# A change to a kernel

A Trainium2 kernel in Tile. Each change is traced through the code before it is run; then its result is given, and at the end why.

## The inputs

From the reference program:

~~~python
kernel_name = 'mk_pixart_seq_d1_seqx_r4_8f379d'
~~~

The reference program's inputs, by name, type and shape:

~~~text
x: float32 [8, 512, 256]
cond_1024: float32 [8, 256]
ctx_1024: float32 [8, 64, 256]
L0_xcond_ln_gamma: float32 [256]
L0_xcond_ln_beta: float32 [256]
L0_xcond_Wq: float32 [256, 256]
L0_xcond_Wk: float32 [256, 256]
L0_xcond_Wv: float32 [256, 256]
L0_xcond_router_W: float32 [768, 3]
L0_xcond_router_b: float32 [3]
L0_xcond_e_w1: float32 [3, 768, 512]
L0_xcond_e_b1: float32 [3, 512]
L0_xcond_e_w2: float32 [3, 512, 256]
L0_xcond_e_b2: float32 [3, 256]
L0_xcond_gate_w1: float32 [768, 256]
L0_xcond_gate_b1: float32 [256]
L0_xcond_gate_w2: float32 [256, 256]
L0_xcond_gate_b2: float32 [256]
L0_xcond_out_w: float32 [256, 256]
L0_xcond_out_b: float32 [256]
~~~

## The kernel

This version passes the check below. Parts that the changes do not touch are left out, as marked.

~~~python
from contextlib import ExitStack
import concourse.bass as bass
import concourse.tile as tile
from concourse import mybir
from concourse.masks import make_identity
from concourse._compat import with_exitstack
F32 = mybir.dt.float32
AF = mybir.ActivationFunctionType
ALU = mybir.AluOpType
AX = mybir.AxisListType
PSUM = bass.MemoryType.PSUM
@with_exitstack
# ... lines 13 to 36 left out
):
    nc = tc.nc
    P = 128
    B, T, H = x.shape
    CT = context.shape[1]
    E, C3, RH = e_w1.shape
    KH = H // P
    NT = T // P
    RC = RH // P
    NE = E * RC
    NCH = NE + H // P
    G0 = E * RH
    R0 = G0 + H
    ED = E - 1
    NP = B // 2
    LN_EPS = 1e-5
    SCALE = float(H) ** -0.5
    const = ctx.enter_context(tc.tile_pool(name="const", bufs=1))
    dram = ctx.enter_context(tc.tile_pool(name="dram", bufs=2, space=bass.MemoryType.DRAM))
    setup = ctx.enter_context(tc.tile_pool(name="setup", bufs=2))
    xpool = ctx.enter_context(tc.tile_pool(name="xpool", bufs=2))
    npool = ctx.enter_context(tc.tile_pool(name="npool", bufs=2))
    work = ctx.enter_context(tc.tile_pool(name="work", bufs=2))
# ... lines 60 to 73 left out
    def h_tile(i, name):
        return hpool.tile([P, E, RC, T], F32, tag=f"h{i}", name=name)
    ident = const.tile([P, P], F32, tag="ident", name="ident")
    eps_t = const.tile([P, 1], F32, tag="eps_t", name="eps_t")
    warm_t = const.tile([P, 1], F32, tag="warm_t", name="warm_t")
    behind_t = const.tile([P, 1], F32, tag="behind_t", name="behind_t")
# ... lines 80 to 84 left out
    TB = 32
    NH = T // 2
    NJ = NH // TB
# ... lines 88 to 102 left out
    def load_x_blocks(b):
        S["xb", b] = xpool.tile([P, KH, T], F32, tag="xb", name=f"xb_{b}")
# ... lines 105 to 139 left out
    NR = NE + 5 * KH + E * KH
    late_rows = []
    r = 0
    for src, n in (
# ... lines 144 to 152 left out
    ):
        if src.shape[0] == B or NE < r < NE + 3 * KH:
            late_rows.append((rows[r : r + n, :], src))
        else:
            nc.gpsimd.dma_start(rows[r : r + n, :], src)
# ... lines 158 to 162 left out
    rb_c = const.tile([ED, 2], F32, tag="rb_c", name="rb_c")
# ... lines 164 to 166 left out
    rwd = const.tile([P, 3 * KH, ED], F32, tag="rwd", name="rwd")
    w1 = const.tile([P, 2 * KH, R0 + ED], F32, tag="w1", name="w1")
    ws = const.tile([P, 3, R0 // (2 * P), P], F32, tag="ws", name="ws")
    S1, S2, S4 = range(3)
    def load_first(g, part):
        src, n = (e_w1[g], RH) if g < E else (gate_w1, H)
        lo = part * KH
        for k in range(KH) if g in (1, 2) and not part else (slice(0, KH),):
            nc.sync.dma_start(
                w1[:, lo : lo + KH, g * RH : g * RH + n][:, k],
                rows_of(src[part * H : (part + 1) * H, :])[:, k],
            )
    def load_anchor(g):
        src = e_w1[g] if g < E else gate_w1
        nc.sync.dma_start(wa[g], rows_of(src[anchor, :]))
    def combine(a, sums, add):
        (a11, a12), (a21, a22) = a
        s1, s2, s4 = sums
# ... lines 185 to 188 left out
    def combine_gate():
        combine(
            [[gw2_sb[:, k, i * P : (i + 1) * P] for k in range(2)] for i in range(2)],
            [gw2s[:, s, :] for s in (S1, S2, S4)],
            nc.gpsimd.tensor_tensor,
        )
    def combine_weights(g):
        n = RH if g < E else H
        qs = slice(g * RH // (2 * P), (g * RH + n) // (2 * P))
        a = w1[:, :KH, g * RH : g * RH + n].rearrange("p k (q i c) -> p k q i c", i=2, c=P)
        combine(
            [[a[:, k, :, i, :] for k in range(2)] for i in range(2)],
            [ws[:, s, qs, :] for s in (S1, S2, S4)],
            nc.gpsimd.tensor_tensor,
        )
    cols = const.tile([P, NR], F32, tag="cols", name="cols")
    b1_c = cols[:, :NCH]
    gamma_c = cols[:, NCH : NCH + KH]
    beta_c = cols[:, NCH + KH : NCH + 2 * KH]
    gb2_c = cols[:, NCH + 2 * KH : NCH + 3 * KH]
    ob_c = cols[:, NCH + 3 * KH : NCH + 4 * KH]
    b2_c = cols[:, NCH + 4 * KH :].rearrange("p (e k) -> p e k", k=KH)
    QB = 32
    condT = const.tile([P, KH, QB], F32, tag="condT", name="condT")
    nc.gpsimd.memset(condT, 0.0)
    vT = const.tile([P, KH, B * CT], F32, tag="vT", name="vT")
    mr = const.tile([P, KH, B, CT], F32, tag="mr", name="mr")
# ... lines 216 to 218 left out
    nc.gpsimd.tensor_copy(w1[:, KH:, R0:], rwd[:, KH : 2 * KH, :])
    for m in range(KH):
        nc.gpsimd.tensor_copy(mr[:, m, :, 0], rwd[:, m, 0:1].to_broadcast([P, B]))
# ... lines 222 to 224 left out
    gg = const.tile([P, H], F32, tag="gg", name="gg")
# ... lines 226 to 232 left out
    def small_transposes():
        pt = bank(2, "pt_rows")
        nc.tensor.transpose(pt[:, :P], rows, ident)
        nc.vector.tensor_copy(cols, pt[:, :NR])
# ... lines 237 to 251 left out
    def transpose_weights(dst, w_sb, i, name):
# ... lines 253 to 258 left out
        nc.scalar.copy(dst.rearrange("p k n -> p (k n)"), pt)
# ... lines 260 to 290 left out
    def keep_keys(m):
        first = m0[:, m * B : (m + 1) * B]
        nc.vector.tensor_tensor(
            mr[:, m, :, 1:], ps_m[m][:, :, 1:], first.unsqueeze(2).to_broadcast([P, B, CT - 1]), ALU.subtract
        )
    rbias = const.tile([P, NP, ED], F32, tag="rbias", name="rbias")
# ... lines 297 to 299 left out
    def router_anchor():
# ... lines 301 to 310 left out
        dst = rrow.rearrange("e (i j) -> e j i", i=2)
        src = ps[:ED, :B].rearrange("e (j i) -> e j i", i=2)
        nc.scalar.activation(dst, src, AF.Identity, bias=rb_c[:, 0:1])
# ... lines 314 to 330 left out
    def store_router_rows(j):
        S["vrd", j] = dram.tile([2, ED, CT], F32, tag="vrd", name=f"vrd_{j}")
        for i in range(2):
            (nc.sync if j else nc.gpsimd).dma_start(
                S["vrd", j][i].rearrange("e c -> c e"), S["vw", j][row_half(i), R0:]
            )
    def spread_router_rows(j):
        vrd = S.pop(("vrd", j))
        S["vr", j] = work.tile([P, ED, 2, TB], F32, tag="vr", name=f"vr_{j}", bufs=1)
# ... lines 340 to 344 left out
    abias = const.tile([P, NCH, B], F32, tag="abias", name="abias")
    ar = {}
    def turned(ps, rows_of_k, weights, first):
        for k in range(KH):
            w = weights[:, k, :].rearrange("p (c i f) -> p i c f", i=P // QB, f=QB)
            for i in range(P // QB):
                dst = ps[i * QB : (i + 1) * QB, first : first + weights.shape[2] // (P // QB)]
                nc.tensor.matmul(
                    dst.rearrange("p (c f) -> p c f", f=QB), rows_of_k[:, k, :], w[:, i, :, :],
                    start=(k == 0), stop=(k == KH - 1),
                )
    def anchor_rows(g):
        ps = bank(3, "ps_ar_e")[:, : KH * QB]
        turned(ps, condT, wa[g], 0)
        ar[g] = setup.tile([P, KH * QB], F32, tag="ar", name="ar_e", bufs=1)
        nc.vector.transpose(ar[g], ps)
    def late_anchors():
        ps = bank(7, "ps_ar")
        for g in range(E):
            turned(ps, condT, wa[g], g * P)
        turned(ps, b2T, ow_sb, E * P)
        blocks = work.tile([P, KH, T], F32, tag="xg", name="ar_blocks", bufs=1)[:, 0, :]
# ... lines 367 to 380 left out
    w2o = const.tile([P, NE, H], F32, tag="w2o", name="w2o")
    w2s = const.tile([P, 3, NE // 2, P], F32, tag="w2s", name="w2s")
    HC = P // 2
    wsub = const.tile([P, 2, 3, E, HC], F32, tag="wsub", name="wsub")
    b2o = const.tile([P, KH, E], F32, tag="b2o", name="b2o")
    b2T = const.tile([P, KH, QB], F32, tag="b2T", name="b2T")
    nc.gpsimd.memset(b2T, 0.0)
    ow_sb = const.tile([P, KH, H], F32, tag="ow_sb", name="ow_sb")
    gw2_sb = const.tile([P, KH, H], F32, tag="gw2_sb", name="gw2_sb")
    gw2s = const.tile([P, 3, P], F32, tag="gw2s", name="gw2s")
    w2 = {}
    def load_blocks(dst, src, halved=0):
        for k, plane in enumerate(dst):
            for i in range(P // TB):
                lo = k * P + i * TB
                n = NH if k * (P // TB) + i < halved else T
                for t in range(0, T, n):
                    nc.sync.dma_start(
                        plane[i * TB : (i + 1) * TB, t : t + n].rearrange("r (j c) -> r j c", c=TB),
                        src[t : t + n, lo : lo + TB].rearrange("(j r) c -> r j c", r=TB),
# ... lines 401 to 412 left out
    def transpose_second(u):
        e, i = u // 2, 2 * (u % 2)
        if u == 0:
            w2["T"] = [
                work.tile([P, T], F32, tag="r22", name="w2T_0", bufs=1),
                work.tile([P, 2, NJ, TB], F32, tag="w", name="w2T_1", bufs=1).rearrange(
# ... lines 419 to 421 left out
        for k in range(KH):
            nc.vector.transpose(
                w2["T"][u % 2][:, k * H : (k + 1) * H], w2[e][k][:, i * P : (i + 2) * P]
            )
    def second_layer(u):
        e, i = u // 2, 2 * (u % 2)
        ps = bank((4, 6, 7, 3)[u % 4], f"ps_w2o_{u}")
        for d in range(2):
            for k in range(KH):
                c = k * H + d * P
                nc.tensor.matmul(
                    ps[:, d * H : (d + 1) * H], w2["T"][u % 2][:, c : c + P], ow_sb[:, k, :],
# ... lines 434 to 439 left out
        if u == 2 * E - 1:
            for p in SPLIT:
                combine_sub(p)
    SPLIT = (2, 4)
# ... lines 444 to 446 left out
        add = nc.gpsimd.tensor_tensor
# ... lines 448 to 463 left out
    def sub_sums(p):
        return [wsub[:, SPLIT.index(p), s] for s in (S1, S2, S4)]
# ... lines 466 to 470 left out
    def sub_temps(j):
        def pieces(flat):
            return [by_e(flat[:, n * E * NH : (n + 1) * E * NH]) for n in range(2)]
        if j == JS:
# ... lines 475 to 480 left out
        held = work.tile([P, 2 * ED * T], F32, tag="pb", name=f"sub_{j}", bufs=1)
# ... lines 482 to 484 left out
    def sub_step(j, p, n):
        (b11, b12), (b21, b22) = sub_blocks(j, p)
        t1, t2 = S["sub", j][p]
        dst, src = {0: (t1, b12), 1: (t1, b11), 5: (t2, b22), 2: (t2, t1), 3: (b12, b22), 4: (b21, t2)}[n]
        if n in (0, 5):
            nc.sync.dma_start(dst, src)
        else:
            nc.gpsimd.dma_start(dst, src, accum_op=ALU.add)
    def sub_operands(j, p, n):
        (a11, a12), (a21, a22) = sub_weights(p)
        s1, s2, s4 = sub_sums(p)
        (b11, b12), (b21, b22) = sub_blocks(j, p)
        t1, t2 = S["sub", j][p]
        return {
            1: (a11, b11), 2: (a12, b21), 3: (s4, b22), 4: (a22, b21),
            5: (s1, t1), 6: (s2, t2), 7: (a21, b12),
        }[n]
    def combine_second(e):
        a = w2o[:, e * RC : (e + 1) * RC, :].rearrange("p (q k) (i c) -> p q k i c", k=2, i=2)
        combine(
            [[a[:, :, k, i, :] for k in range(2)] for i in range(2)],
            [w2s[:, s, e * RC // 2 : (e + 1) * RC // 2, :] for s in (S1, S2, S4)],
# ... lines 507 to 512 left out
                b2o[:, i, 1:], b2o[:, i, 1:], b2o[:, i, 0:1], None, ALU.subtract
            )
        nc.vector.tensor_tensor(b2o[:, :, 0], b2o[:, :, 0], ob_c, ALU.add)
    S = {}
    def statistics(b, t0, t1):
        j, i = b // 2, b % 2
        if b % 2 == 0 and t0 == 0:
            S["mv", j] = work.tile([P, 2, NT, nc.vector.BN_AGGR_DIM], F32, tag="mv", name=f"mv_{j}")
            S["sd", j] = work.tile([P, 2, NT], F32, tag="sd", name=f"sd_{j}")
        for t in range(t0, t1):
            st = work.tile([P, nc.vector.BN_STATS_DIM], F32, tag="st", name=f"st_{b}_{t}")
            nc.vector.bn_stats(st, x_sb[b][:, t, :])
            nc.vector.bn_aggr(S["mv", j][:, i, t, :], st)
    def deviation(j, i):
        nc.scalar.activation(S["sd", j][:, i, :], S["mv", j][:, i, :, 1], AF.Sqrt, bias=eps_t)
    def normalize(b, t0=0, t1=NT):
        mv, sd = (S[n, b // 2][:, b % 2] for n in ("mv", "sd"))
        if t0 == 0:
            S["rstd", b] = work.tile([P, NT], F32, tag="rstd", name=f"rstd_{b}")
            nc.vector.reciprocal(S["rstd", b], sd)
        rstd = S["rstd", b]
        xn = x_sb[b]
        for t in range(t0, t1):
            nc.vector.tensor_scalar(
# ... lines 537 to 543 stand in the diff
            )
        else:
            nc.scalar.activation(
                dst, src, AF.Identity, bias=beta_c[:, k : k + 1], scale=gamma_c[:, k : k + 1]
            )
    def transpose_x(b):
        S["nxT", b] = npool.tile([P, KH, T], F32, tag="nxT", name=f"nxT_{b}")
        for k in range(KH):
            pt = misc(f"pt_x_{b}_{k}")
            for t in range(NT):
                nc.tensor.transpose(
                    pt[:, t * P : (t + 1) * P], S["xn", b][:, t, k * P : (k + 1) * P], ident
                )
            scale_x(S["nxT", b][:, k, :], k, pt, b > k)
    def logits(j):
        if ("lg", j) not in S:
            S["lg", j] = work.tile([P, E, NJ], F32, tag="lg", name=f"lg_{j}")
            nc.gpsimd.memset(S["lg", j][:, 0, :], 0.0)
        return S["lg", j]
    def router_part(b, t0=0, t1=NT):
        j, a = b // 2, b % 2
        lg = logits(j)
        junk = work.tile([P, H], F32, tag="pv", name=f"junk_{b}", bufs=1)
        sums = lg[:, 2, a * NT : (a + 1) * NT]
        if j == 0:
            if t0 == 0:
                S["ls", b] = work.tile([P, NT], F32, tag="ls", name=f"ls_{b}")
            sums = S["ls", b]
        for t in range(t0, t1):
            nc.vector.scalar_tensor_tensor(
                junk, S["xn", b][:, t, :], 1.0, gg, ALU.mult, ALU.mult, accum_out=sums[:, t : t + 1]
            )
        if j == 0 and t1 == NT:
            for h in range(2):
                for q in range(NT):
                    nc.gpsimd.tensor_copy(
                        lg[side(a, h), 2, q::NT], sums[q * TB : (q + 1) * TB, 2 * h : 2 * h + 2]
                    )
    def store_x(b):
        j, a = b // 2, b % 2
        if a == 0:
            S["xd", j] = dram.tile([2, T, H], F32, tag="xd", name=f"xd_{j}")
        for i, h in SIDES:
            nc.sync.dma_start(tile_rows(S["xd", j][i], a, h), S["xn", b][side(i, h), :, :])
    def regroup_x(b):
        xg = work.tile([P, KH, T], F32, tag="xg", name=f"xg_{b}", bufs=1)
        load_blocks([xg[:, k, :] for k in range(KH)], S["xd", b // 2][b % 2])
        S["xg", b] = xg
    def transpose_blocks(b):
        xg = S.pop(("xg", b))
        nxT = npool.tile([P, KH, T], F32, tag="nxT", name=f"nxT_{b}")
# ... lines 595 to 601 stand in the diff
            S["T", j] = work.tile([P, 3, T], F32, tag="T", name=f"T_{j}", bufs=1)
        t1, t2, t4 = (S["T", j][:, i, :] for i in range(3))
        t3 = b12
# ... lines 605 to 610 stand in the diff
            for k in range(KH):
                for i, h in SIDES:
                    nc.tensor.matmul(
                        ps[side(i, h), g * NH : (g + 1) * NH],
                        mr[:, k, 2 * j + i, g * TB : (g + 1) * TB],
                        S["nxT", 2 * j + i][:, k, h * NH : (h + 1) * NH],
                        start=(k == 0),
                        stop=(k == KH - 1),
                    )
        S["ps_s", j] = ps
    def exponents(j):
        ps = S.pop(("ps_s", j))
        w = work.tile([P, 2, NJ, TB], F32, tag="w", name=f"w_{j}", bufs=1)
        S["w", j] = w
        tokens = w.rearrange("p g j c -> p j g c")
        nc.vector.transpose(w.rearrange("p g j c -> p (g j c)"), ps)
        (nc.scalar.copy if j else nc.vector.tensor_copy)(logits(j)[:, 1, :], w[:, 0, :, 0])
        nc.vector.memset(w[:, 0, :, 0], 0.0)
        mx = work.tile([P, NJ], F32, tag="mx", name=f"mx_{j}")
        nc.vector.tensor_reduce(mx, tokens, AX.XY, ALU.max)
        sm = work.tile([P, NJ], F32, tag="sm", name=f"sm_{j}")
        S["sm", j] = sm
        if j == 0:
            nc.vector.tensor_tensor(w, w, by_token(mx), ALU.subtract)
            nc.scalar.activation(w, w, AF.Exp, scale=SCALE)
            return
        nmx = work.tile([P, NJ], F32, tag="nmx", name=f"nmx_{j}")
        nc.vector.tensor_scalar_mul(nmx, mx, -SCALE)
        for t in range(NJ):
            nc.scalar.activation(
                w[:, :, t, :], w[:, :, t, :], AF.Exp, bias=nmx[:, t : t + 1], scale=SCALE,
# ... lines 642 to 649 left out
    def softmax(j):
        w, sm = S["w", j], S.pop(("sm", j))
        rs = work.tile([P, NJ], F32, tag="rs", name=f"rs_{j}")
        nc.vector.reciprocal(rs, sm)
        nc.vector.tensor_tensor(w, w, by_token(rs), ALU.mult)
    def turn_weights(j):
        wT, w = work.tile([P, T], F32, tag="wT", name=f"wT_{j}", bufs=1), S["w", j]
# ... lines 657 to 663 left out
    def evidence_logits(j):
        w, vr = S["w", j], S["vr", j]
        S["le", j] = le = work.tile([P, ED, NJ], F32, tag="le", name=f"le_{j}")
        for e in range(ED):
            pv = work.tile([P, 2, NJ, TB], F32, tag="pv", name=f"pv_{j}_{e}", bufs=1)
# ... lines 669 to 674 left out
    def router_logits(j):
# ... lines 676 to 680 left out
        mx = work.tile([P, NJ], F32, tag="rmx", name=f"rmx_{j}")
# ... lines 682 to 685 left out
    def router_exp(j):
        S["ex", j] = work.tile([P, E, NJ], F32, tag="ex", name=f"ex_{j}")
        nc.scalar.activation(S["ex", j], S.pop(("lg", j)), AF.Exp)
    pr = const.tile([P, TB], F32, tag="pr", name="pr")
    nc.gpsimd.memset(pr, 0.0)
    def router(j):
        ex = S.pop(("ex", j))
        sm = work.tile([P, NJ], F32, tag="rsm", name=f"rsm_{j}")
        nc.vector.tensor_reduce(sm, ex.rearrange("p e j -> p j e"), AX.X, ALU.add)
        rs = work.tile([P, NJ], F32, tag="rrs", name=f"rrs_{j}")
# ... lines 696 to 700 left out
    def spread_probabilities(j):
        n = E * NJ
        prT = work.tile([P, TB], F32, tag="prT", name=f"prT_{j}", bufs=1)
        nc.vector.transpose(prT, pr)
        pd = dram.tile([len(SIDES), E * NH], F32, tag="pd", name=f"pd_{j}")
        for q, (i, h) in enumerate(SIDES):
# ... lines 707 to 709 left out
        first = [work.tile([P, T], F32, tag=f"r1{i + 1}", name=f"pb0_{j}_{i}", bufs=1) for i in range(2)]
        rest = work.tile([P, 2, 2, ED, NH], F32, tag="pb", name=f"pb_{j}", bufs=1)
        for i in range(2):
            nc.gpsimd.dma_start(by_side(first[i]), pd[2 * i : 2 * i + 2, :NH].partition_broadcast(P))
# ... lines 714 to 718 left out
        S["pb", j] = first, rest
    def probabilities(j, i, e):
        first, rest = S["pb", j]
        return rest[:, i, :, e - 1, :] if e else by_side(first[i])
    def by_side(flat):
        return flat.rearrange("p (h t) -> p h t", h=2)
    def value_weights(j, g, copy=nc.scalar.copy, whole=True):
        if ("vw", j) not in S and j > JS:
            S["vw", j] = w1[:, KH, :]
        elif ("vw", j) not in S:
            S["vw", j] = work.tile([P, R0 + ED], F32, tag="vw", name=f"vw_{j}", bufs=1)
        n0, n1 = (g * RH, (g + 1) * RH) if g < E else (G0, R0 + ED)
        vw = S["vw", j][:, n0:n1]
        ps = misc(f"ps_vw_{j}_{g}")[:, : n1 - n0]
        for k in range(KH):
            nc.tensor.matmul(
                ps,
                vT[:, k, j * 2 * CT : (j + 1) * 2 * CT],
                w1[:, KH + k, n0:n1],
# ... lines 738 to 743 left out
    def value_differences(j, g):
        odd = (w1[:, KH, :] if j > JS else S["vw", j])[CT:, g * RH : (g + 1) * RH]
        odd = odd.rearrange("p (q i c) -> p q i c", i=2, c=P)
        nc.vector.tensor_tensor(odd[:, :, 0, :], odd[:, :, 0, :], odd[:, :, 1, :], ALU.subtract)
    JS = NP - 2
    late_v = {}
    def block_rows(n):
        ctx_of = [slice((JS + i) * 2 * CT, (JS + i + 1) * 2 * CT) for i in range(2)]
        v = [[vT[:, k, ctx_of[i]] for k in range(KH)] for i in range(2)]
        free = [vT[:, k, i * P : (i + 1) * P] for k in range(KH) for i in range(2)]
        if n is None:
            (a11, a12), (a21, a22) = v
            s1, s2, s4, s3 = free
            for dst, p, m, op in (
                (s1, a21, a22, ALU.add), (s2, s1, a11, ALU.subtract),
                (s3, a11, a21, ALU.subtract), (s4, a12, s2, ALU.subtract),
            ):
                nc.vector.tensor_tensor(dst, p, m, op)
# ... lines 762 to 765 left out
    def block_columns(part):
        if part not in late_v:
            if part == 0:
                c0, n = 0, RH
                t4 = const.tile([P, RH], F32, tag="late_t4", name="late_t4")
                ts = ow_sb.rearrange("p k n -> p (k n)"), mr[:, :, : B // 2, :], t4
            else:
                c0, n = 2 * RH, RH // 2
                ts = ow_sb[:, 0, :], ow_sb[:, 1, :], mr[:, 0, : B // 2, :].rearrange("p b c -> p (b c)")
            w = [
                [w1[:, KH + k, c0 + i * n : c0 + (i + 1) * n] for i in range(2)] for k in range(KH)
            ]
            late_v[part] = w, ts
# ... lines 779 to 781 left out
    def late_difference(part, n):
        ((b11, b12), (b21, b22)), ts = block_columns(part)
        t1, t2, t4 = (t.rearrange("p k b c -> p k (b c)") if len(t.shape) > 3 else t for t in ts)
        dst, p, m = ((t1, b12, b11), (t2, b22, t1), (b12, b22, b12), (t4, b21, t2))[n]
        wide = next((a for a in (dst, p, m) if len(a.shape) > 2), dst)
        nc.vector.tensor_tensor(like(dst, wide) if len(dst.shape) == 2 else dst,
                                *(like(a, wide) if len(a.shape) == 2 else a for a in (p, m)), ALU.subtract)
    def late_product(part, n, ps, start=False):
        ((b11, b12), (b21, b22)), ts = block_columns(part)
        t1, t2, t4 = (t.rearrange("p k b c -> p k (b c)") if len(t.shape) > 3 else t for t in ts)
        rhs = {1: b11, 2: b21, 3: b22, 4: t4, 5: t1, 6: t2, 7: b12}[n]
        product(like(ps, rhs), block_rows(n), rhs, start)
    def late_homes(part):
        (c0, n) = (0, RH) if part == 0 else (2 * RH, RH // 2)
        first, second = S["vw", JS], w1[:, KH, :]
        return [a[:, c0 + i * n : c0 + (i + 1) * n] for a in (first, second) for i in range(2)]
    def late_values(part, banks):
        n = RH if part == 0 else RH // 2
        u, y, z = (bank(i, f"ps_late_{m}")[:, :n] for i, m in zip(banks, "uyz"))
        def plus(dst, ps):
            nc.vector.tensor_tensor(dst, dst, ps, ALU.add)
        def first():
# ... lines 804 to 817 left out
        def fourth():
# ... lines 819 to 822 left out
            for g in (0, 1) if part == 0 else (2,):
                value_differences(JS, g)
        return first, second, third, fourth
    GROUPS = (NE // 2, *range(NE // 2))
    U, Z, Y = {}, {}, {}
# ... lines 828 to 830 left out
    def half_product(ps, lhsT, rhs, half, start, ts):
        prior_half, prior = last_half.get(ps.name, (half, None))
        if prior_half == half or start:
            ins = product(ps[:, ts], lhsT, rhs, start)
        else:
# ... lines 836 to 844 left out
            ins = product(ps[:, ts], lhsT, rhs, start)
# ... lines 846 to 854 left out
    def silu(j, n, i, d, src=None):
        c = 2 * GROUPS[n] + d
        h = chunk(n, i, d)
        nc.scalar.activation(
            h, h if src is None else src, AF.Silu, bias=abias[:, c, 2 * j + i : 2 * j + i + 1]
# ... lines 860 to 874 left out
    def nx_operands(j, n, which):
        q = GROUPS[n]
        c = 2 * q
        A, Bx, T_ = S["nxT", 2 * j], S["nxT", 2 * j + 1], S["T", j]
        def a(k, d):
            return w1[:, k, (c + d) * P : (c + d + 1) * P]
        dst, lhsT, rhs = {
            1: (U, a(0, 0), A[:, 0, :]),
            2: (Y, a(1, 0), A[:, 1, :]),
            3: (Z, ws[:, S4, q, :], Bx[:, 1, :]),
            4: (U, a(1, 1), T_[:, 2, :]),
            5: (Z, ws[:, S1, q, :], T_[:, 0, :]),
            6: (U, ws[:, S2, q, :], T_[:, 1, :]),
            7: (U, a(0, 1), Bx[:, 0, :]),
        }[which]
        return dst.get(n), lhsT, rhs
    def nx_product(j, n, which, start=False):
        product(*nx_operands(j, n, which), start=start)
    def weigh_chunk(j, m, i, d):
        q = GROUPS[m]
        if d is None:
            b12 = hidden(j, q, 0, 1)
            nc.vector.tensor_tensor(b12, b12, hidden(j, q, 0, 0), ALU.subtract)
# ... lines 898 to 908 left out
    def gate_layer(j, steps):
        n = 0
        def run(point):
            for step in steps.get(point, ()):
                step()
        for i in range(2):
            for k in range(KH):
                S["hg", i, k] = hpool.tile([P, T], F32, tag=f"hg{i}{k}", name=f"hg_{2 * j + i}_{k}")
# ... lines 917 to 919 left out
        run(1)
        nx_product(j, n, 5, True)
        keep_part(n, 1, 1, Z[n])
        run(5)
# ... lines 924 to 926 left out
        run(6)
        nx_product(j, n, 3)
        run(3)
        nx_product(j, n, 7)
        run("sums")
        add(n, 1, 1, U[n])
        run(7)
    SLOTS = (
# ... lines 935 to 944 left out
        "P6.1 P2.2 | g1",
        "P1.3 P3.2 | a00.2",
        "P6.2 P6.1 | g2 g3",
        "P3.2 P1.3 | k10.1 nm0.0",
        "Y.1 P5.3 | nm0.1 k00.3 nm0.2",
        "P5.1 Z.3 | nm0.3 xd0 s00.2 nm1.0 nm1.1",
        "Y.3 P6.2 | k11.1 nm1.2 nm1.3 xd1 xb0 xg xb1",
        "P7.1 P2.1 | w00.2 k10.2 lg0.0",
        "P5.3 P2.3 | a10.2",
        "P6.3 P7.1 | a00.1 s10.2 a00.3 k11.3",
        "P7.2 V.1 | a11.1 s00.1",
        "P1.4 P6.3 | w10.2 s00.3 w00.1",
        "Y.4 P7.2 | s11.1 w00.3 k10.3",
        "P1.6 P1.4 | a11.2",
        "U.1 P3.3 | w11.1 s11.2 lg0.1 k00.4",
# ... lines 960 to 962 left out
        "P6.4 P3.1 | s01.1 lg1.2 lg1.3",
        "P7.3 P4.2 | w01.1",
        "P3.1 P6.4 | df.2 s01.2",
        "P6.6 P7.3 | w01.2 k10.4 a10.1",
        "P3.3 P5.6 | a11.3 s10.1",
        "P1.5 P6.6 | a10.3 s11.3 w10.1",
# ... lines 969 to 973 left out
        "P6.5 P4.3 | s00.4 k11.6 w00.4",
        "P7.6 Z.4 | s01.3",
        "P5.5 P6.5 | w01.3",
        "P2.5 P7.6 | k10.5 k11.5 vs",
        "Y.5 P3.6 | a11.6",
# ... lines 979 to 982 left out
        "U.6 P3.5 | k11.4 a11.5",
        "P2.6 V.6 | a11.4 s11.5 s11.4 w11.5",
        "P3.5 P2.5 | w11.4",
        "P4.5 V.4 | a10.5",
        "U.5 P2.6 | a00.5 s10.5 s00.5",
        "U.4 P3.4 | w10.5 a00.6",
        "P4.4 P4.5 | w00.5 s00.6",
        "P3.6 P4.6 | df.5 s01.5 w00.6",
        "P3.4 P4.4 | s01.6 a10.6",
# ... lines 992 to 1003 left out
    ORDER_3 = (
# ... lines 1005 to 1010 left out
        "ys.1 Z.5/1 P1.5t/0 s10.0 P5.5b/0 P5.2t/0 E2.1/0 cA2.2 P5.2t/1 g0 E2.1/1 P6.1t/0 "
        "cA3.1 P5.5b/1 g1 P6.1t/1 k11.2 P1.5b/0 Y.1/0 g3 P1.5b/1 P5.5t/0 J3.1 ys.2 V10.2 "
        "P5.5t/1 P6.1b/0 Y.1/1 va3.1 P6.1b/1 k11.5 P6.2t/0 E2.2 s00.1 P6.2t/1 g2 Z.4/0 J2.2 "
        "V10.3 Z.4/1 Y.2/0 zs.1 P6.2b/0 Y.2/1 P6.2b/1 va2.2 P5.4t/0 P7.1b/0 s00.2 w00.1 "
# ... lines 1015 to 1019 left out
        "P4.2b/0 P1.4t/0 va3.2 P4.2b/1 s01.1 P6.3t/0 vb2.1 E2.3/0 V10.5 K3.2 E2.3/1 U.2/0 "
        "ys.5 P6.3b/0 U.2/1 P6.3b/1 vb3.2 P4.2t/0 E2.5/0 P6.5t/0 w01.1 E2.5/1 P6.5t/1 Z.6/0 "
        "w11.2 P4.2t/1 Z.6/1 Y.5/0 df.2 P6.5b/0 s01.2 Y.5/1 P6.5b/1 P5.6t/0 P1.6b/0 s00.5 "
        "w01.2 Y.3/0 P1.6b/1 Y.3/1 zs.5 P5.6b/0 P1.4t/1 P5.6b/1 s00.3 w00.5 P1.6t/0 E3.5/0 "
        "P7.5t/0 ys.4 V.5/0 P7.5t/1 V.5/1 w00.3 P1.6t/1 E3.5/1 Y.4/0 P6.4b/0 ys.6 P5.6t/1 "
        "s10.5 P6.4b/1 P6.3t/1 E2.4 k11.6 Y.6/0 w10.5 P6.6b/0 Y.6/1 P7.5b/0 df.5 P6.4t/0 "
        "P6.6b/1 P6.4t/1 zs.3 V10.6 E2.6 Y.4/1 P7.5b/1 zs.4 P6.6t/0 s00.6 P7.3b/0 P6.6t/1 "
# ... lines 1027 to 1045 left out
    SLOTS_0 = (
# ... lines 1047 to 1054 left out
        "P6.1 Z.2 | s00.0 a00.1 lp1.1",
        "Y.2 P4.0 | s00.1 lp1.2",
        "P5.2 V.1 | lp1.3 lx s01.0 rl",
        "P2.2 P6.1 | k11.2",
        "P1.6 P3.1 | k10.1",
        "P1.3 P2.2 | rs",
        "P3.1 P3.2 | a00.2 rx",
        "P6.2 P1.3 | a10.1",
        "P2.3 V.2 | st0.0 c2 cg st0.1",
        "P7.1 P6.2 | st0.2",
        "P1.5 Z.3 | st0.3 k00.3 r k10.2",
        "P3.2 P7.1 | s00.2 st1.0",
        "Y.3 P1.5 | a10.2 s10.1",
        "P6.3 P1.6 | a11.1 s10.2 st1.1 k00.5",
        "P7.2 P2.3 | st1.2 k00.6 st1.3",
        "P1.4 P6.3 | s11.1 a00.3",
# ... lines 1071 to 1118 left out
    def half_layers(j):
# ... lines 1120 to 1122 left out
        def target(kind, n):
            role = kind[0] if kind[0] != "P" else nx_role(kind)
            dst = banks_of[role]
# ... lines 1126 to 1133 left out
        def half(token, k):
            kind, n = token.split(".")
            n = int(n)
            dst, start = target(kind, n)
            rows = row_half(k)
            if kind[0] == "P":
                ps, lhsT, rhs = nx_operands(j, n, int(kind[1]))
                half_product(ps, lhsT[rows, :], rhs[rows, :], k, start, slice(0, T))
                return
            c = 2 * GROUPS[n] + (k if kind in ("Y", "Z") and n else 1 - k if n else kind in ("U", "W"))
            half_product(
                dst[n], S["vw", j][rows, c * P : (c + 1) * P], S["wT", j][rows, :], k, start,
                slice(0, T),
            )
        b0 = 2 * j + 2
        simple = {
            "vw": lambda: [value_differences(j, g) for g in ((1,) if j < JS else () if j == JS else (2,))],
# ... lines 1151 to 1164 left out
        for n in range(4):
            simple[f"v{n}"] = lambda n=n: (
                late_difference(0, n) if j == JS - 1
                else value_differences(j + 1, n) if j == JS and n < E else None
            )
        simple["vs"] = lambda: block_rows(None) if j == JS - 1 else None
        simple["wi"] = lambda: begin_inner() if j == JS else None
# ... lines 1172 to 1178 left out
        def step(token):
# ... lines 1180 to 1191 left out
            kind, n = token.split(".")
# ... lines 1193 to 1220 left out
        for slot in slots:
            products, steps = slot.split("|")
            for k, token in enumerate(products.split()):
                half(token, k)
            for token in steps.split():
                step(token)
        if not j:
            for u, tokens in enumerate(UNITS_0):
                for token in tokens.split():
                    step(token)
                second_layer(u)
        S["late", j] = [lambda t=tokens: [step(x) for x in t.split()] for tokens in late]
    TOP, BOTTOM = row_half(0), row_half(1)
    LOW, HIGH = slice(0, NH), slice(NH, T)
    def inner_tiles():
        first, second = (xpool.tile([P, NT, H], F32, tag="x", name=f"inner_{i}") for i in range(2))
        first, second = (t.rearrange("p t h -> p (t h)") for t in (first, second))
        S["wi"] = (
            first[:, : 2 * E * P].rearrange("p (s m c) -> p s m c", s=2, c=P),
            ow_sb.rearrange("p k n -> p (k n)")[:, : E * P].rearrange("p (m c) -> p m c", c=P),
        )
        S["in"] = second[:, :T], second[:, T:], first[:, 2 * E * P :]
    def inner_factors(p):
        if p == 2:
            w = w1[:, 1, :G0].rearrange("p (m f c) -> p m f c", f=RC, c=P)
            n1, n2 = w[:, :, 0, :], w[:, :, 2, :]
        else:
            w = ws[:, S4, : NE // 2, :].rearrange("p (m f) c -> p m f c", f=2)
# ... lines 1249 to 1252 left out
        add = nc.vector.tensor_tensor
# ... lines 1254 to 1278 left out
    def inner_x(j, steps):
        x2, x3 = (S["nxT", 2 * j + i][:, 1, :] if ("nxT", 2 * j + i) in S else None for i in range(2))
        c1, c2, c3 = S["in"]
        sub = lambda dst, p, q: nc.vector.tensor_tensor(dst, p, q, ALU.subtract)
        todo = {
            "x1": lambda: nc.scalar.copy(c2[TOP, LOW], x2[BOTTOM, HIGH]),
            "x2": lambda: nc.scalar.copy(c1[BOTTOM, LOW], c1[TOP, HIGH]),
            "x3": lambda: nc.scalar.copy(c1[BOTTOM, HIGH], c2[TOP, HIGH]),
            "x4": lambda: nc.scalar.copy(c3[TOP], x3[BOTTOM, HIGH]),
            "d1": lambda: sub(c1[TOP, LOW], x2[TOP, HIGH], x2[TOP, LOW]),
            "d2": lambda: sub(c1[TOP, HIGH], c2[TOP, LOW], c1[TOP, LOW]),
            "d3": lambda: sub(c2[TOP, HIGH], x3[TOP, HIGH], x3[TOP, LOW]),
            "d4": lambda: sub(c2[TOP, LOW], c2[TOP, LOW], x2[TOP, HIGH]),
            "d5": lambda: sub(c1[BOTTOM, LOW], x2[BOTTOM, LOW], c1[BOTTOM, LOW]),
# ... lines 1293 to 1298 left out
    def inner_product(j, p, m, n):
        x = S["nxT", 2 * j + p - 2][:, 1, :]
        c1, c2, c3 = S["in"]
        wide, narrow = S["wi"]
        def a(v):
            q = 2 * m + v
            return w1[:, 1, 2 * q * P : (2 * q + 1) * P] if p == 2 else ws[:, S4, q, :]
# ... lines 1306 to 1315 left out
    def last_half_layers(j):
# ... lines 1317 to 1337 left out
        def run_half(key, half, lhsT, rhs, ts):
            start = key not in banks
            half_product(bank_for(key), lhsT, rhs, half, start, ts)
# ... lines 1341 to 1343 left out
        def products(kind, n, part):
            ts = (LOW, HIGH)[part]
            if kind in EVIDENCE:
# ... lines 1347 to 1351 left out
                run_half(
                    f"{role}.{n}", half, S["vw", j][rows, c * P : (c + 1) * P], S["wT", j][rows, ts], ts
                )
            elif kind[0] == "P":
# ... lines 1356 to 1359 left out
                run_half(f"{'Z' if kind[1] == '5' else 'U'}.{n}", int(half), lhsT[rows, :], rhs[rows, ts], ts)
            elif kind[0] == "E":
                n, p = int(n), int(kind[1])
                m, v = (n - 1) // 2, (n - 1) % 2
                run_half(
                    f"{'Y' if p == 2 else 'X'}.{n}", 1, *inner_product(j, p, m, 4 if v else 2 + part), ts
                )
            else:
                m, p = int(n), int(kind[1])
                s, half, ts = {
                    "I": ((5, 0, HIGH), (1, 0, LOW))[part], "J": (6, p - 2, LOW), "K": (7, 0, LOW),
                }[kind[0]]
                run_half(f"I{p}.{m}", half, *inner_product(j, p, m, s), ts)
        def quarters(p, m):
            return S["h", p - 2, m].rearrange("p r (a t) -> p (r a) t", t=NH)
        def step(token):
            if common(token):
                return
            kind, n = token.split(".")
            part = 0
            if "/" in n:
                n, part = n.split("/")
# ... lines 1382 to 1414 left out
            else:
                i, d = int(kind[1]), int(kind[2])
                src = {"s01": "U"}.get(kind) if not n else {"s00": "Y", "s10": "X", "s01": "U"}.get(kind)
                silu(j, n, i, d, None if src is None else read(f"{src}.{n}"))
        hidden_tiles(j)
        for token in ORDER_3.split():
            step(token)
        S["late", j] = [lambda t=tokens: [step(x) for x in t.split()] for tokens in LATE_3]
    gate_sums = {}
    def gate_differences(j, steps=range(4)):
        (b11, b12), (b21, b22) = [[S["hg", i, k] for i in range(2)] for k in range(2)]
        if 0 in steps:
            gate_sums[j] = [
                work.tile([P, T], F32, tag=tag, name=f"g_{name}_{j}", bufs=n)
                for name, tag, n in (("t2", "r21", 1), ("t3", "yb", 2), ("t4", "yb", 2))
            ]
        t2, t3, t4 = gate_sums[j]
        todo = ((b12, b12, b11), (t2, b22, b12), (t3, t2, b11), (t4, b21, t2))
        for n in steps:
            dst, p, m = todo[n]
            nc.vector.tensor_tensor(dst, p, m, ALU.subtract)
    def outputs(j, steps):
        last = j == NP - 1
        if last:
            for p in SPLIT:
                restore_sub(p)
        def run(point):
            for step in steps.get(point, ()):
                step()
        hg = [[S["hg", i, k] for i in range(2)] for k in range(2)]
        (b11, b12), (b21, b22) = hg
        gw = [[gw2_sb[:, k, i * P : (i + 1) * P] for k in range(2)] for i in range(2)]
        def scratch_x(tag):
            return work.tile([P, T], F32, tag=tag, name=f"g_{tag}_{j}", bufs=1)
        def gate(k, i, src, part=None):
            if part is not None:
                nc.vector.tensor_tensor(hg[k][i], src, part, ALU.add)
                src = hg[k][i]
            nc.scalar.activation(hg[k][i], src, AF.Sigmoid, bias=gb2_c[:, k : k + 1])
        t2, t3, t4 = gate_sums.pop(j)
        g1, g2, g22 = scratch_x("r11"), scratch_x("r12"), scratch_x("r22")
        u, z, y = (bank(i, f"ps_g{n}_{j}") for n, i in (("u", 0), ("z", 2), ("y", 4)))
        product(u, gw[0][0], b11, start=True)
        product(z, gw2s[:, S1, :], b12, start=True)
# ... lines 1459 to 1462 left out
        run("first")
        spares(6, 7, 4)
        product(y, gw[0][1], b21, start=True)
        product(u, gw2s[:, S2, :], t2)
# ... lines 1467 to 1469 left out
        run("second")
        product(z, gw2s[:, S4, :], b22)
        gate(0, 1, g2, z)
        run("third")
        run("values")
        product(u, gw[1][0], t3)
        gate(1, 1, g22, u)
        run("begin")
        weigh_last()
        run("gate")
# ... lines 1480 to 1487 left out
        def fourth_differences():
            def quarters(k, i, e, at):
                return S["h", i, e].rearrange("p c (h t) -> p (c h) t", h=2)[:, at, :]
            for e in range(E):
                for lo, step, op in ((1, 3, ALU.subtract), (0, 5, ALU.add)):
                    d, b21 = (
# ... lines 1494 to 1496 left out
                    nc.vector.tensor_tensor(d, b21, d, op)
        def subtract(dst, other):
            (k, i), (k2, i2), (k3, i3) = dst, *other
# ... lines 1500 to 1505 left out
        def bias_sum(role, i, row):
            r = work.tile([P, T], F32, tag=role, name=f"{role}_{j}", bufs=1)
            nc.scalar.activation(
                by_side(r), probabilities(j, row, 1), AF.Identity, bias=b2o[:, i, 0:1],
                scale=b2o[:, i, 1:2],
# ... lines 1511 to 1516 left out
        def keep(r, ps):
            nc.vector.tensor_tensor(r, r, ps, ALU.add)
        def store(yb, i, row, ts, queues):
            rows_out = out[2 * j + row, ts, :].rearrange("(j r) c -> r j c", r=TB)
            for m in range(P // TB):
                lo = i * P + m * TB
                queues[m % len(queues)].dma_start(
                    rows_out[:, :, lo : lo + TB],
                    yb[m * TB : (m + 1) * TB, ts].rearrange("r (j c) -> r j c", c=TB),
                )
        def finish(r, ps, i, row):
            nc.vector.tensor_tensor(r, r, ps, ALU.add)
            finish_sum(r, i, row)()
        def weigh_sum(r, i, row):
            nc.vector.tensor_tensor(r, r, S["hg", row, i], ALU.mult)
        def finish_sum(r, i, row):
            weigh_sum(r, i, row)
            return turn_sum(r, i, row)
        def turn_sum(r, i, row):
            yb = work.tile([P, T], F32, tag="yb", name=f"yb_{2 * j + row}_{i}")
            nc.vector.transpose(yb, r)
            def send():
                nc.gpsimd.dma_start(yb, S["xb", 2 * j + row][:, i, :], accum_op=ALU.add)
                store(yb, i, row, slice(0, T), (nc.sync,))
            return send
        def finish_early(r, i, row):
            xb = S["xb", 2 * j + row][:, i, :]
            yb = work.tile([P, T], F32, tag="yb", name=f"yb_{2 * j + row}_{i}")
# ... lines 1545 to 1547 left out
        def gated(ps, i, row, ts):
            g = S["hg", row, i][:, ts]
            nc.vector.tensor_tensor(g, ps, g, ALU.mult)
            return g
        def finish_late(r, ps, i, row):
            g = gated(ps, i, row, slice(0, T))
            nc.vector.tensor_tensor(r, r, g, ALU.add)
            nc.vector.transpose(g, r)
            store(g, i, row, slice(0, T), (nc.scalar, nc.sync))
        def split_products(sums, send):
            chain, banks = (
                {p: bank(b, f"ps_{name}{p}_{j}") for p, b in zip(SPLIT, bs)}
                for name, bs in (("chain", (0, 2)), ("split", (5, 4)))
            )
            tile_ = work.tile([P, KH, T], F32, tag="xg", name=f"sub_g_{j}", bufs=1)
            rest = {p: tile_[:, n, :] for n, p in enumerate(SPLIT)}
            near, far = ({p: (TOP, BOTTOM)[sub_rows(p)[n]] for p in SPLIT} for n in range(2))
# ... lines 1565 to 1568 left out
            def both(n):
                todo = [(home(p, n), *sub_operands(j, p, n)) for p in SPLIT]
                for e in range(E):
                    for ps, lhs, rhs in todo:
                        product(ps, lhs[:, e, :], rhs[:, e, :], start=n in (1, 2, 4, 5) and e == 0)
            def read(n, dst, rows, ts):
                for p in SPLIT:
                    src, to = home(p, n), dst[p][rows[p], ts]
                    if ts == slice(0, T):
                        src, to = src.unsqueeze(1).to_broadcast([HC, 2, NH]), by_side(to)
                    nc.scalar.copy(to, src)
            both(1)
            read(1, rest, near, LOW)
            both(2)
            for p in (4, 2):
                sub_step(j, p, 4)
            send()
            run("split")
            both(6)
            read(6, rest, near, HIGH)
            both(5)
            read(5, banks, far, HIGH)
            both(7)
            read(7, rest, far, slice(0, T))
            both(3)
            for p in SPLIT:
# ... lines 1595 to 1602 stand in the diff
        ug = u
        u, y, z = (bank(i, f"ps_{n}2_{j}") for i, n in ((1, "u"), (3, "y"), (5, "z")))
        experts(u, lambda q: a(q, 0, 0), 0, 0, start=True)
        product(ug, gw[1][1], t4)
        gate(1, 0, ug)
        keep(r11, u)
# ... lines 1609 to 1640 stand in the diff
            run("P3")
            experts(u, lambda q: a(q, 1, 0), 0, 0)
            keep(r21, u)
            keep(r22, u)
# ... lines 1645 to 1652 stand in the diff
            return
        def turn_rest(r):
            rest = work.tile([P, 2, NT, P], F32, tag="xg", name="rest", bufs=1)
            for n, part in enumerate((S["hg", 0, 0], r)):
                pt = misc(f"pt_rest_{n}")
                for t in range(NT):
                    ts = slice(t * P, (t + 1) * P)
                    nc.tensor.transpose(pt[:, ts], part[:, ts], ident)
                nc.scalar.copy(rest[:, n, :, :].rearrange("p t c -> p (t c)"), pt)
            return rest
        def token_experts(ps, t):
            for q in range(NQ):
                product(ps, hidden(j, q, 1, 0)[:, t * P : (t + 1) * P], a(q, 0, 1), start=q == 0)
        def finish_rows(y, rest, ps, t, queue):
            nc.vector.tensor_tensor(y, ps, rest[:, 0, t, :], ALU.mult)
            nc.vector.tensor_tensor(y, y, rest[:, 1, t, :], ALU.add)
            queue.dma_start(out[2 * j, t * P : (t + 1) * P, :P], y)
        subtract((0, 1), ((1, 0), (0, 1)))
        experts(z, combo(S4), 1, 1)
        finish_early(r11, 0, 0)
        finish_early(r21, 1, 0)
        finish(r12, z, 0, 1)
        experts(u, lambda q: a(q, 1, 0), 0, 0)
        finish(r22, u, 1, 1)
        rest = turn_rest(r11)
# ... lines 1678 to 1681 left out
        finish_late(r21, u, 1, 0)
        y = work.tile([P, NT, P], F32, tag="yb", name="y_rows")
        for t in range(NT):
            finish_rows(y[:, t, :], rest, tokens[t], t, nc.sync if t % 2 else nc.scalar)
    with tc.manual_schedule(engines=None):
# ... lines 1687 to 1692 left out
        for dst, src in late_rows:
            nc.scalar.dma_start(dst, src)
# ... lines 1695 to 1745 left out
        combine_x(0, nc.vector, (0, 1))
        spares(5, 4, 7, 6)
        scores(0)
        def begin_softmax():
            exponents(0)
            combine_x(0, nc.vector, (2,))
        def end_softmax():
# ... lines 1753 to 1758 left out
            combine_x(0, nc.vector, (3,))
# ... lines 1760 to 1771 left out
        for j in range(NP):
            within, between = {}, {}
            def put(where, n, step, *args):
                where.setdefault(n, []).append(lambda: step(*args))
            spares(7, 5)
            if j == 0:
# ... lines 1778 to 1789 left out
                put(within, "sums", end_softmax)
                put(within, 7, value_product, 2)
                put(within, 7, copy_values)
                put(within, 7, end_setup)
            elif j < JS:
                put(within, 3, value_weights, j, 1, nc.scalar.copy, False)
            elif j == JS:
                first, second, third, fourth = late_values(1, (6, 5, 7))
                put(within, 1, first)
                put(within, 5, second)
                put(within, 6, lambda third=third: third()())
                put(within, 7, fourth)
            if j + 1 < NP:
                b0, b1 = 2 * j + 2, 2 * j + 3
                if j + 2 < NP:
                    put(between, "split", load_x, b0 + 2)
                    put(between, "last", load_x, b1 + 2)
                else:
                    put(between, "first", inner_weights, ((3, 1), (2, 1), (2, 2), (2, 4)))
                    put(between, "second", inner_weights, ((3, 2), (2, 3)))
                    put(between, "third", inner_weights, ((3, 3), (3, 4)))
                    put(between, "P1", inner_x, j + 1, ("x1",))
                put(between, "begin", transpose_blocks, b0)
                put(between, "gate", regroup_x, b1)
# ... lines 1814 to 1819 stand in the diff
                    put(between, "P3", inner_x, j + 1, ("d1", "d2", "d3", "d4", "x2", "x3"))
                if j + 1 == JS:
                    put(between, "P6", lambda: late[1]())
                put(between, "P6", scores, j + 1)
                if j + 1 == JS:
                    put(between, "P6", lambda: late.append(late[2]()))
                if j + 1 < JS:
                    put(between, "P6", value_weights, j + 1, 2, nc.scalar.copy, False)
                    put(between, "P3", value_differences, j + 1, 2)
                put(between, "P6", exponents, j + 1)
                if j + 1 == JS:
                    put(between, "P6", lambda: late.pop()())
# ... lines 1832 to 1842 stand in the diff
                    put(between, "P1", late_start)
                    put(between, "P5", lambda: late[0]())
                put(between, "P7", softmax, j + 1)
                if j + 1 < JS:
                    put(between, "P7", value_weights, j + 1, 0)
                put(between, "P7", evidence_logits, j + 1)
                put(between, "P7", router_logits, j + 1)
                put(between, "turn", turn_weights, j + 1)
                put(between, "turn", router_exp, j + 1)
            gate_layer(j, within)
            (half_layers if j + 1 < NP else last_half_layers)(j)
            outputs(j, between)
_INS = ["x", "cond_1024", "ctx_1024"] + [
    "L0_xcond_" + n
    for n in (
        "ln_gamma", "ln_beta", "Wq", "Wk", "Wv", "router_W", "router_b", "e_w1", "e_b1", "e_w2",
        "e_b2", "gate_w1", "gate_b1", "gate_w2", "gate_b2", "out_w", "out_b",
    )
]
_OUTS = [((8, 512, 256), "float32")]
def kernel(**inputs):
    import numpy as _np
    import concourse.bacc as _bacc
# ... lines 1866 to 1874 left out
    for i, (shape, dtype) in enumerate(_OUTS):
# ... lines 1876 to 1882 left out
~~~

## The check

Each version is built for the chip and then run in the instruction-level simulator with its race detector on. The run must end, and the outputs must be finite and agree with the reference within bounds. A version can fail by a data race, a semaphore race, a deadlock, NaN or inf, wrong values, a read of memory that it has not written, or a refusal by the build. The simulator fills memory that was never written with NaN and refuses most reads of bytes that still belong to an earlier tile. Tile gives a tile its slot at its first write; tiles of one tag take their slots in the order in which the code first writes them, while other ready work may be reordered; a deadlock over slots is found when the kernel is built. The race detector takes semaphore waits and drains, with what follows from them, as order. Queue order serves between TensorE's matmuls and transposes, except in the row-tile case below; on another engine it does not order a compute instruction's write after an earlier compute instruction's read, whatever the distance. It also counts as data races, when nothing orders them, two engines on one PSUM bank and 32-partition quadrant, reads included; two matmuls from different row tiles of one tiling mode into one bank and quadrant; and two Pool instructions in which different Q7 cores both read or both write the same 16 partitions, the cores being counted from each operand's start partition. A wait on an engine's compute instruction covers its earlier compute instructions. Most reads of SBUF or PSUM bytes last written under another tensor's name are refused, padding included.

## Change 1, to the kernel above

~~~diff
--- before.py
+++ after.py
@@ -537,7 +537,16 @@
                 xn[:, t, :], x_sb[b][:, t, :], mv[:, t, 0:1], rstd[:, t : t + 1], ALU.subtract, ALU.mult
             )
         S["xn", b] = xn
-    def scale_x(dst, k, src, vector):
+    signed = const.tile([P, 2 * KH], F32, tag="signed", name="signed")
+    def turn_signs():
+        for a in (w1[:, 0, :R0], ws[:, S2], ws[:, S4], *(mr[:, k, 2 + k :: 2, :] for k in range(KH))):
+            nc.scalar.mul(a, a, -1.0)
+    def scale_x(dst, k, src, vector, turned=False):
+        if turned:
+            nc.scalar.activation(
+                dst, src, AF.Identity, bias=signed[:, KH + k : KH + k + 1], scale=signed[:, k : k + 1]
+            )
+            return
         if vector:
             nc.vector.tensor_scalar(
                 dst, src, gamma_c[:, k : k + 1], beta_c[:, k : k + 1], ALU.mult, ALU.add
@@ -595,7 +604,7 @@
         S["nxT", b] = nxT
         for k in range(KH):
             nc.vector.transpose(nxT[:, k, :], xg[:, k, :])
-            scale_x(nxT[:, k, :], k, nxT[:, k, :], False)
+            scale_x(nxT[:, k, :], k, nxT[:, k, :], False, b % 2 == k)
     def combine_x(j, engine, ts=range(4)):
         b11, b21, b12, b22 = (S["nxT", 2 * j + i][:, k, :] for i in range(2) for k in range(KH))
         if 0 in ts:
@@ -605,6 +614,17 @@
         for i, (dst, p, q) in enumerate(((t1, b12, b11), (t2, b22, t1), (t3, b22, b12), (t4, b21, t2))):
             if i in ts:
                 engine.tensor_tensor(dst, p, q, ALU.subtract)
+    def add_x(j, ts):
+        b11, b21, b12, b22 = (S["nxT", 2 * j + i][:, k, :] for i in range(2) for k in range(KH))
+        if 0 in ts:
+            S["T", j] = work.tile([P, 3, T], F32, tag="T", name=f"T_{j}", bufs=1)
+        t1, t2, t4 = (S["T", j][:, i, :] for i in range(3))
+        if 0 in ts:
+            for dst, src in ((t1, b12), (t2, b22), (t4, b21)):
+                nc.sync.dma_start(dst, src)
+        for i, (dst, src) in enumerate(((t1, b11), (t2, t1), (b12, b22), (t4, t2))):
+            if i in ts:
+                nc.gpsimd.dma_start(dst, src, accum_op=ALU.add)
     def scores(j):
         ps = misc(f"ps_s_{j}")
         for g in range(2):
@@ -1595,8 +1615,9 @@
                 nc.vector.tensor_tensor(sums[p], sums[p], rest[p], ALU.add)
             run("last")
             both(4)
-            for p in SPLIT:
+            for i, p in enumerate(SPLIT):
                 keep(sums[p], banks[p])
+                weigh_sum(sums[p], i, 0)
         r11, r22, r12, r21 = (
             bias_sum(f"r{i + 1}{row + 1}", i, row) for i, row in ((0, 0), (1, 1), (0, 1), (1, 0))
         )
@@ -1609,32 +1630,37 @@
         run("P1")
         experts(z, combo(S1), 0, 1, start=True)
         subtract((0, 1), ((1, 1), (0, 1)))
+        keep(r22, z)
+        run("P8")
         weigh_more()
         if not last:
+            run("x0")
             sub_temps(j)
             for n in (0, 5, 1, 2):
                 sub_step(j, 2, n)
-        keep(r22, z)
-        run("P8")
+            run("x1")
         subtract((0, 0), ((0, 1), (0, 0)))
         run("P5")
         experts(u, combo(S2), 0, 1)
         keep(r12, u)
         if not last:
             fourth_differences()
+            sub_step(j, 4, 5)
             if j == JS:
+                run("P6")
                 (b11, b12), _ = sub_blocks(j, 4)
                 nc.vector.tensor_tensor(S["sub", j][4][0], b12, b11, ALU.add)
-            for n in (5,) if j == JS else (0, 5, 1):
-                sub_step(j, 4, n)
-            run("t1")
+            else:
+                for n in (0, 1):
+                    sub_step(j, 4, n)
+            run("x2")
             sub_step(j, 4, 2)
             for p in SPLIT:
                 sub_step(j, p, 3)
-            run("t2")
         else:
             gpsimd_behind(r12[:, 0:1])
-        run("P6")
+        if j != JS:
+            run("P6")
         if not last:
             experts(z, combo(S4), 1, 1)
             finish(r12, z, 0, 1)
@@ -1645,8 +1671,7 @@
             send = finish_sum(r22, 1, 1)
             run("P7")
             split_products({2: r11, 4: r21}, send)
-            finish_sum(r11, 0, 0)()
-            weigh_sum(r21, 1, 0)
+            turn_sum(r11, 0, 0)()
             run("turn")
             turn_sum(r21, 1, 0)()
             run("P4")
@@ -1814,6 +1839,9 @@
                 put(between, "values", value_weights, j + 1, E)
                 put(between, "begin", store_router_rows, j + 1)
                 put(between, "P1", spread_router_rows, j + 1)
+                if j == 0:
+                    put(between, "first", lambda: nc.scalar.mul(signed, cols[:, NCH : NCH + 2 * KH], -1.0))
+                    put(between, "P1", turn_signs)
                 put(between, "P8", transpose_blocks, b1)
                 if j == JS:
                     put(between, "P8", inner_x, j + 1, ("x4",))
@@ -1832,11 +1860,9 @@
                     put(between, "P3", lambda: late[3]())
                     for n in range(4):
                         put(between, "P3", late_difference, 1, n)
-                for point, ts in (
-                    (("t2", (0, 1)), ("split", (2, 3))) if j == JS
-                    else (("t1", (0,)), ("t2", (1,)), ("P3", (2,)), ("split", (3,)))
-                ):
-                    put(between, point, combine_x, j + 1, nc.gpsimd, ts)
+                for n, ts in enumerate(((0,), (1,), (3,))):
+                    put(between, f"x{n}", add_x, j + 1, ts)
+                put(between, "P6", add_x, j + 1, (2,))
                 if j + 1 == JS:
                     def late_start():
                         late[:] = late_values(0, (0, 2, 4))
~~~

### Trace

**1. Hunks.**
- (a) A new const tile `signed` [P, 2*KH]. `turn_signs` scales `w1[:, 0, :R0]`, `ws[:, S2]`, `ws[:, S4]` and `mr[:, k, 2+k::2, :]` in place. `scale_x` gains `turned`.
- (b) `transpose_blocks` passes `b % 2 == k`.
- (c) `add_x` makes `T_{j}` (tag T, bufs 1) by sync copies and gpsimd accumulating DMAs.
- (d) `split_products` weighs both sums right after `keep`.
- (e) `keep(r22, z)` and P8 move ahead of `weigh_more` and `sub_temps`. Points x0, x1, x2 replace t1, t2. For j == JS, P6 comes earlier.
- (f) `finish_sum(r11, 0, 0)()` plus `weigh_sum(r21, 1, 0)` becomes `turn_sum(r11, 0, 0)()`.
- (g) `signed` is written at "first" and `turn_signs` runs at "P1", both at j = 0.
- (h) The `combine_x` puts become `add_x` at x0, x1, x2 and P6.

**2. Constants.** `GROUPS = (NE // 2, *range(NE // 2))` and the tokens reach n = 6, so NE = 12. With B = 8, NP = 4 and JS = 2. KH = 2 and T = 512. With 2*CT = P (the `odd = ...[CT:` split), CT = 64. Later pairs are j = 1, 2, 3, with b = 2..7.

**3. Sign algebra.** Is every product unchanged? In `add_x`, b11 = (i0,k0), b21 = (i0,k1), b12 = (i1,k0), b22 = (i1,k1). `b % 2 == k` negates b11 and b22.
- Old: t1 = b12−b11, t2 = b22−t1, t3 = b22−b12, t4 = b21−t2.
- New: t1 = b12+(−b11), which is the old t1. t2 becomes −b22+t1 = −(old t2). b12 becomes b12−b22 = −(old t3). t4 = b21−(old t2), which is the old t4.

So b11, t2, b22 and t3 are negated. `nx_operands` pairs 1 with `a(0, 0)` and 7 with `a(0, 1)`, both `w1[:, 0, ...]`; 3 with `ws[:, S4]`; 6 with `ws[:, S2]`. Exactly these are negated. Products 2, 4 and 5 use `w1[:, 1]` and S1 with unturned operands. The gate chunk is c = 12, columns 1536..1791, inside `:R0`. The signs agree.

**4. Scores.** `mr[:, k, 2 * j + i, ...]` multiplies `nxT[2j+i][:, k]`. The slice gives k = 0: b = 2, 4, 6 and k = 1: b = 3, 5, 7, matching the turned planes. Column 0 (the router term) is negated along with the rest, so it also cancels. Pair 0 uses b = 0, 1, which are untouched, and `transpose_x` passes no `turned`. Closed.

**5. Inner products of the last pair.** `inner_product` uses `nxT[2j+p-2][:, 1]`. For p = 2 that is b21 with `w1[:, 1]`, neither turned. For p = 3 it is b22 (turned) with `ws[:, S4]` (turned), and `inner_factors` reads that same S4. `inner_weights` is put when j+2 == NP, so at j = 2, after the turn at j = 0. Sums on each side are linear (`d1`, `d3` and so on keep x2 and x3 separate as printed), so the two minus signs cancel. The left-out lines of `inner_weights` cannot be checked, but in-plane sums keep the sign.

**6. When the turn happens.** Does pair 0 still read old-sign weights afterwards? `gate_layer(0)` and `half_layers(0)` are emitted before `outputs(0)`, and P1 is inside it. The experts read w2 combinations. `value_weights` reads `w1[:, KH + k]`, planes 2 and 3. The scalar writes follow the PE reads through Tile's tracked WAR. `scores(1)` sits at P6, after P1 in the code. Every turned byte was written earlier: `load_first` fills w1, `combine_weights` fills all 7 ws groups, and `mr` gets column 0 from `rwd` and the rest from `keep_keys`. `mr[:, :, : B // 2, :]` becomes scratch from `late_difference` at j == JS−1 = 1, after `scores(1)`, and only b = 4..7 are read later. Closed.

**7. `signed`.** Is it written before use? "first" precedes "begin", where `transpose_blocks(2)` runs. It is −`cols[:, NCH:NCH+4]`: gamma at 0..1, beta at 2..3, read as `scale=signed[:, k]` and `bias=signed[:, KH + k]`. The result is −(gamma·x+beta). An ACTIVATE takes `[128,1]` pointer scale and bias, as the Trainium skill on ScalarE states. The tile is tiny, so the space sum is skipped.

**8. `add_x` ordering, trip j = 0 (pair 1).**
- P8: `transpose_blocks(3)`, now emitted before x0, so all four planes exist.
- x0: `T_1` is allocated; `nc.sync.dma_start(dst, src)` runs three times, then t1 += b11.
- x1: t2 += t1.
- x2: ts (3,), t4 += t2.
- P6: ts (2,), b12 += b22. Its put follows `put(between, "P6", scores, j + 1)`, so scores read the clean b12 first.

Could the b12 accumulate overtake the t1 copy or the scores? The Trainium skill on DMA says queue position does not order dependent DMAs and a completion semaphore must be waited for. These are ordinary Tile accesses to tracked tiles, so Tile emits those waits (WAR for the copy and matmuls, RAW for each chain). Source and destination planes are distinct fp32 SBUF slices. Accumulation is issued from GpSimd, the engine the skill requires. Each destination element is named once.

**9. Slot T.** `T_{j+1}` is first written at x0 instead of t1 or t2. The printed readers of `T_j` are `nx_operands`, all emitted before `outputs(j)`. Could the JS branch of `sub_temps` (left out) hold `T_j`? The old code took `T_{j+1}` at t2, before `split_products` reads the temps, so such an alias would already have ended in a deadlock over slots when the kernel was built, and the old kernel passes. No printed line places another reader between x0 and t1.

**10. Moved P8, `keep`, `weigh_more`.** `sub_temps` takes tag "pb", whose former tile `pb_j` is read by weighing; `weigh_more` still precedes `sub_temps`. `keep(r22, z)` only empties bank 5 sooner, after `experts(z, ...)`. P8 uses xg, nxT and, for JS, c3, none of which weighing or the printed `sub_step` lines write. Closed.

**11. Sub steps for p = 4.** Old order was 0, 5, 1; new is 5, 0, 1. Step 5 is t2 ← b22, and 0/1 build t1, so they commute. `fourth_differences()` still comes first. For JS, t1 is the vector add, then step 2 (t2 += t1), then step 3 (b12 += b22). The t1 add reads b12 before step 3 changes it. Correct.

**12. P6 earlier for JS.** At j = 2 it holds `scores(3)`, `exponents(3)` and `add_x(3, (2,))`. No matmul stood between the new and old positions, so the bank rotation sees the same sequence. The `w` slot goes to `w_3`, while `turn_weights` and `evidence_logits` of pair 2 are long emitted. `late[1]` belongs to j = 1, where P6 stays after x2. `add_x` (2,) at JS runs after x0, so `S["T", 3]` exists.

**13. Weighed sums.** Is either sum weighed twice or with the wrong gate? `{2: r11, 4: r21}` with enumerate gives r11·hg[0,0] and r21·hg[0,1], the old factors, once each. Afterwards only `turn_sum` is called on both. The yb order r22, r11, r21 is kept. In the last pair `split_products` is not used; the `finish` calls there are unchanged.

**14. Removed points.** t1, t2 and the `combine_x` puts on P3 and split vanish together. All four sums are still made, in x0, x1, x2 and P6, before `gate_layer(j+1)`. `combine_x(0, ...)` remains for pair 0.

**15. Weighing.** No printed line leads to a fault. The riskiest access is the in-place `b12 += b22` at P6. It is closed by the scores put standing ahead of it and by Tile's WAR wait on the t1 copy. Remaining doubt lies in left-out lines (JS temps, `inner_weights`). The forecast is a pass.

Verdict before the run: it passes the check (chance of passing: 82 in 100).

### Result

The version passed the check. It also gave the right result on a Trainium2 chip.

## Why change 1 passed

A near version read memory that it had not written, or went out of bounds:

~~~text
RuntimeError: Attempt to read data for sbuf tensor signed_131 (id: 31) accessed memory that's uninitialized
~~~

From that version to this one:

~~~diff
--- before.py
+++ after.py
@@ -540,5 +540,4 @@
     signed = const.tile([P, 2 * KH], F32, tag="signed", name="signed")
     def turn_signs():
-        nc.scalar.mul(signed, cols[:, NCH : NCH + 2 * KH], -1.0)
         for a in (w1[:, 0, :R0], ws[:, S2], ws[:, S4], *(mr[:, k, 2 + k :: 2, :] for k in range(KH))):
             nc.scalar.mul(a, a, -1.0)
@@ -1842,4 +1841,5 @@
                 put(between, "P1", spread_router_rows, j + 1)
                 if j == 0:
+                    put(between, "first", lambda: nc.scalar.mul(signed, cols[:, NCH : NCH + 2 * KH], -1.0))
                     put(between, "P1", turn_signs)
                 put(between, "P8", transpose_blocks, b1)
~~~

The easiest place to break was the first read of `signed`. `transpose_blocks(2)` is put at "begin" of `outputs(0)` and, since `b % 2 == k` holds for k = 0, `scale_x` reads `signed[:, 0:1]` as scale and `signed[:, 2:3]` as bias.

The near version wrote `signed` only inside `turn_signs`, which is put at "P1". `outputs` calls `run("first")`, then `run("begin")`, then `run("P1")`, so there the read was traced before any write. Tile orders a read only behind writes already traced, so nothing could make it wait. The message says that `signed_131` was read uninitialized; it does not name the reader, which is likely this activation.

Here `put(between, "first", lambda: nc.scalar.mul(signed, ...))` puts the write ahead of "begin", and the values stay valid for all later pairs. The deciding rule is the check's refusal of unwritten memory, confirmed by the message; the order comes from the code.

The in-place turn itself may stay at "P1": between "begin" and "P1" no printed line multiplies turned planes of pair 1 by the weights, and `scores(1)` comes at "P6". Negated b11, t2, b22 and b12−b22 meet the negated `w1[:, 0, :R0]`, `ws[:, S2]` and `ws[:, S4]`.

The trace in hindsight. Step 7 decided it: it set the write at "first" against the read at "begin", exactly the order that the near version had wrong. Steps 3 and 4 carry the values: the recount gives t2 = t1 − b22, t4 = b21 + t1 − b22, and `mr` entries 2, 4, 6 for k = 0 and 3, 5, 7 for k = 1.

Step 15 named the `b12` accumulate as riskiest rather than the `signed` read. Steps 5, 9 and 10 leaned on left-out lines of `inner_weights`, `sub_temps` and weighing; the pass settles those for this kernel in the simulator, and the separate chip run gave the right result.

To carry over. When a change adds a constant tile that is derived inside a hook schedule, compare the hook of its write with the earliest hook that reads it, in the order in which the hooks are run, not the order in which they are put.
